# Decoder layer: self-attention, cross-attention and table-quantised feed-forward over eight batches

A Trainium2 kernel in raw Bass, and a series of changes to it. Each change is traced through the code, then its result is given.

Each engine runs its own instruction queue inside one block, and semaphores order all sharing between queues. In the self-attention stage every batch takes `SUB` = 24 steps, three positions for each of eight key-value units. The tensor queue issues `scores`, a slice of an earlier batch's output projection, `turn_probs` three steps behind and `weighted` five behind. The vector queue finds maxima and inverses, copies position 1 of each unit into the four-slot `probT`, copies each finished unit from `OBANK` to `att`, and adds projection groups from `WBANK` into `y1`. The scalar queue computes exponentials, copies the other positions and splits `att` into high parts, while the Pool queue scales probabilities and computes the inverse deviations.

## The inputs

The reference program's inputs, by name, type and shape:

~~~text
x: float32 [8, 256, 1024]
ctx_4096: float32 [8, 256, 1024]
L0_attn_w_qkv: float32 [1024, 1536]
L0_attn_w_o: float32 [1024, 1024]
L0_xattn_Wq: float32 [1024, 1024]
L0_xattn_bq: float32 [1024]
L0_xattn_Wk: float32 [1024, 1024]
L0_xattn_bk: float32 [1024]
L0_ffn_qweight: int32 [8, 1024, 32]
L0_ffn_lut4: float32 [1024, 16]
L0_ffn_lut8: float32 [1024, 256]
L0_ffn_bias: float32 [1024]
~~~

## The kernel

This version passes the check below. Parts that the changes do not touch are left out, as marked.

~~~python
import math
from contextlib import ExitStack
import numpy as np
import concourse.bass as bass
from concourse import mybir
F32, F32R, I32 = mybir.dt.float32, mybir.dt.float32r, mybir.dt.int32
ALU, ACT, AX = mybir.AluOpType, mybir.ActivationFunctionType, mybir.AxisListType
P = 128
BATCH, SEQ, D = 8, 256, 1024
TOK = BATCH * SEQ
TILES = TOK // P
KT = D // P
HEADS, KVH, HD = 32, 8, 32
REP = HEADS // KVH
KCOLS = KVH * HD
QKV = HEADS * HD + 2 * KCOLS
ROPE = HEADS * HD + KCOLS
RB = ROPE // P
BANK = 512
SLOTS = 4
EPS = 1e-5
MASKED = -1e30
BITS, LEVELS = 4, 16
GROUP = 512
GT = GROUP // P
GROUPS = TOK // GROUP
PICKS = 15
ACC_USES = KT + 1 + 2 * GT
CROSS_SCALE = 1.0 / math.sqrt(D)
# ... lines 30 to 35 left out
def decoder_layer(nc, x, ctx_in, w_qkv, w_o, wq, bq, wk, bk, qweight, lut4, bias, rope, out):
    qk_scr = nc.dram_tensor("qk_scr", (2, ROPE, TOK), F32, kind="Internal").ap()
    v_scr = nc.dram_tensor("v_scr", (TOK, KCOLS), F32, kind="Internal").ap()
    x1_scr = nc.dram_tensor("x1_scr", (TOK, D), F32, kind="Internal").ap()
    x2_scr = nc.dram_tensor("x2_scr", (TOK, D), F32, kind="Internal").ap()
    f_scr = nc.dram_tensor("f_scr", (2, D, D), F32, kind="Internal").ap()
# ... lines 42 to 44 left out
    with top:
        def area():
            stack = ExitStack()
            def sb(name, shape, dt=F32):
                return stack.enter_context(nc.sbuf_tensor(name, shape, dt))
            return stack, sb
        def parts(stack, name, shape):
            hi = stack.enter_context(nc.sbuf_tensor(f"{name}_hi", shape, F32R))
            with nc.sbuf_tensor(f"{name}_in", shape, F32) as whole:
                pass
            return hi, stack.enter_context(nc.sbuf_tensor(f"{name}_lo", shape, F32R)), whole
        def sem(name):
            return top.enter_context(nc.semaphore(name))
        def sems(name, n):
            return [sem(f"{name}{i}") for i in range(n)]
        bank = [top.enter_context(nc.psum_tensor(f"bank{i}", [P, BANK], F32)) for i in range(8)]
        def const(name, shape, dt=F32):
            return top.enter_context(nc.sbuf_tensor(name, shape, dt))
# ... lines 63 to 115 left out
        for name, shape in (("pad_wq", [P, 2, KT, D]), ("pad_ctx", [P, GT, D])):
            a3_wk.enter_context(nc.sbuf_tensor(name, shape, F32))
# ... lines 118 to 133 left out
        x2T_hi, x2T_lo = sb("x2T_hi", [P, 2, KT, P], F32R), sb("x2T_lo", [P, 2, KT, P], F32R)
        y3 = sb("y3", [P, 2, D])
        bias_bc = sb("bias_bc", [P, D])
        st3, mv3, rv3 = sb("st3", [P, 2, 2, 6]), sb("mv3", [P, 2, 2]), sb("rv3", [P, 2, 2])
        a5.close()
        consts_step, consts_done, tab_ld = sem("consts_step"), sem("consts_done"), sem("tab_ld")
        w_ld, x_ld = sems("w_ld", KT), sems("x_ld", 2)
        w_hi_ready, w_lo_ready = sem("w_hi_ready"), sem("w_lo_ready")
        xps_ready, xT_hi_ready, xT_lo_ready = sem("xps_ready"), sem("xT_hi_ready"), sem("xT_lo_ready")
        qkv_done, raw_ready, cos_done, sin_done, turned_ready = (
            sems("qkv_done", 3), sems("raw_ready", 3), sems("cos_done", 3), sems("sin_done", 3), sems("turned_ready", 3))
        qps_ready, qT_hi_ready, qT_lo_ready = sems("qps_ready", 3), sem("qT_hi_ready"), sem("qT_lo_ready")
        qhi_st, qlo_st, v_stored = sem("qhi_st"), sem("qlo_st"), sems("v_stored", 2)
        planes_ld, lut_ld, bits_ready, lutx_ready, pick_step = (
            sem("planes_ld"), sem("lut_ld"), sem("bits_ready"), sem("lutx_ready"), sem("pick_step"))
        fps_ready, f_hi_ready, f_lo_ready, f_stored = sem("fps_ready"), sem("f_hi_ready"), sem("f_lo_ready"), sem("f_stored")
        wo_ld, wo_hi_ready, wo_lo_ready = sem("wo_ld"), sem("wo_hi_ready"), sem("wo_lo_ready")
        wq_ld, wq_hi_ready, wq_lo_ready = sem("wq_ld"), sem("wq_hi_ready"), sem("wq_lo_ready")
        unit_ld, s_done, nmax_ready, exp_done, rinv_ready, prob_ready = (
            sems("unit_ld", SLOTS), sem("s_done"), sem("nmax_ready"), sem("exp_done"), sem("rinv_ready"), sem("prob_ready"))
        pT_done, pT_act, pT_dve, pv_done, att_ready, att_hi_ready, att_lo_ready = (
            sem("pT_done"), sem("pT_act"), sem("pT_dve"), sem("pv_done"), sem("att_ready"), sem("att_hi_ready"),
            sem("att_lo_ready"))
        wo_done, wo_pair, y1_part, y1_stats, y1_mv, y1_var, y1_rstd, y1_ready = (
            sem("wo_done"), sem("wo_pair"), sem("y1_part"), sem("y1_stats"), sem("y1_mv"), sem("y1_var"), sem("y1_rstd"), sem("y1_ready"))
        y1_ld, x1_stored = sems("y1_ld", 2), sems("x1_stored", 2)
        wk_ld, b_ld, wk_hi_ready, wk_lo_ready = sems("wk_ld", 2), sem("b_ld"), sem("wk_hi_ready"), sem("wk_lo_ready")
        sel0_ready, bhi_ready, blo_ready, bprod_ready, bpart_ready, bA_done, bA_ready, cps_done, cD_ready = (
            sem("sel0_ready"), sem("bhi_ready"), sem("blo_ready"), sem("bprod_ready"), sem("bpart_ready"), sem("bA_done"),
            sem("bA_ready"), sem("cps_done"), sem("cD_ready"))
        m_done, m_hi_ready, m_lo_ready, u_done, ucol_ready, uhi_ready, upad_ready = (
            sem("m_done"), sem("m_hi_ready"), sem("m_lo_ready"), sem("u_done"), sem("ucol_ready"), sem("uhi_ready"),
            sem("upad_ready"))
        ctx_ld, x1_ld = sems("ctx_ld", 2), sems("x1_ld", GT)
        cps_ready, cps_free, cT_hi_ready = sem("cps_ready"), sem("cps_free"), sem("cT_hi_ready")
        x1ps_ready, x1ps_free, x1T_hi_ready = sem("x1ps_ready"), sem("x1ps_free"), sem("x1T_hi_ready")
        acc_done, acc_free, k_hi_ready, d_hi_ready = sem("acc_done"), sem("acc_free"), sem("k_hi_ready"), sem("d_hi_ready")
        s2_main, s2_done, nmax2_raw, nmax2_ready, exp2_done, rinv2_ready, p2T_done, p2T_ready = (
            sem("s2_main"), sem("s2_done"), sem("nmax2_raw"), sem("nmax2_ready"), sem("exp2_done"), sem("rinv2_ready"),
            sem("p2T_done"), sem("p2T_ready"))
        y2_stats, y2_mv, y2_var, y2_rstd, y2_ready, x2_stored = (
            sem("y2_stats"), sem("y2_mv"), sem("y2_var"), sem("y2_rstd"), sem("y2_ready"), sems("x2_stored", GT))
        f_ld, bias_ld, x2_ld = sem("f_ld"), sem("bias_ld"), sems("x2_ld", 2)
        x2ps_ready, x2T_hi_ready, x2T_lo_ready, x2b_ready, ffn_done = (
            sem("x2ps_ready"), sem("x2T_hi_ready"), sem("x2T_lo_ready"), sem("x2b_ready"), sem("ffn_done"))
        y3_part, y3_stats, y3_mv, y3_var, y3_rstd, y3_ready, out_stored = (
            sem("y3_part"), sem("y3_stats"), sem("y3_mv"), sem("y3_var"), sem("y3_rstd"), sem("y3_ready"),
            sems("out_stored", 2))
        CHUNK_BANK = (bank[0], bank[1], bank[2])
        XPS = (bank[3], bank[4])
        QPS = (bank[5], bank[6], bank[7])
        QBLK = ((0, 4), (4, 8), (8, 10))
        PIECE = (((0, 256, 0), (256, 512, 1)), ((512, 1024, 1),), ((1024, 1280, 1),))
        SUB = 3 * KVH
        LAG = 3
        PV_LAG = LAG + 2
        OUT_LAG = PV_LAG + 0
        SBANK = (bank[0], bank[1], bank[2])
        TBANK = (bank[3], bank[4])
        OBANK = bank[5]
        WBANK = (bank[6], bank[7])
        WO_STEP = 2
        ADD_STEP = {13: (1, 0), 14: (1, 1), 20: (1, 2), 2: (2, 3)}
        RSTD_STEP = {14: (1, 0), 2: (2, 1)}
        NORM_STEP = {16: (1, 0), 4: (2, 1)}
        SPLIT_STEP = {22: (0, 0), 23: (0, 1), 1: (1, 2), 5: (1, 3)}
        Q_TAIL_STEP, F_TAIL_STEP = 2, 8
        WQ_STEP = 10
        def heads_of(pos):
            return (0, 1) if pos == 0 else (2, 3) if pos == 1 else (0, 1, 2, 3)
        def probT_used(b, k):
            return 2 * (KVH * b + k // 3) - (2 if k % 3 == 0 else 1)
        def keys_of(pos):
            return 2 * P if pos < 2 else P
        CPS, X1PS, ACC, SPS = (bank[0], bank[1]), (bank[2], bank[3]), (bank[4], bank[5]), (bank[6], bank[7])
        ROW_SUM = KT - 1
        def key_use(it):
            return it - 1 if it else ACC_USES - 3
        def att_use(t, half, last):
            return KT + 2 * t + half + (1 if t == GT - 1 and not last else 0)
        def use_of(g, i):
            return ACC_USES * g + i + 1
        def acc_bank(a, i):
            return ACC[use_of(a, i) % 2]
        X2PS, YPS = (bank[2], bank[3]), (bank[0], bank[1])
        block = top.enter_context(nc.Block())
        def wait(eng, s, value):
            if not (isinstance(value, int) and value <= 0):
                eng.wait_ge(s, value)
        def wait_alone(eng, s, value):
            wait(eng, s, value)
            eng.nop(nofuse=True)
        @block.sync
        def _(sp):
            def load_x(n, slot):
                sp.dma_start(x_st[:, slot, :], xt[bass.ds(n * P, P), :]).then_inc(x_ld[slot], 16)
            def load_planes(b):
                sp.dma_start(planes[:, :, :], qweight[0:BITS, bass.ds(b * P, P), :].rearrange("q o w -> o q w"))\
                  .then_inc(planes_ld, 16)
            def load_lut(b):
                sp.dma_start(lut[:, :], lut4[bass.ds(b * P, P), :]).then_inc(lut_ld, 16)
            load_x(0, 0)
            for kt in range(KT):
                rows = w_qkv[kt * P:(kt + 1) * P, :]
                sp.dma_start(w_in[:, kt, KCOLS:ROPE], rows[:, 0:HEADS * HD]).then_inc(w_ld[kt], 16)
                ends = w_in[:, kt, :].rearrange("p (s c) -> p s c", c=KCOLS)[:, 0:QKV // KCOLS:QKV // KCOLS - 1, :]
                sp.dma_start(ends, rows[:, HEADS * HD:QKV].rearrange("p (s c) -> p s c", c=KCOLS))\
                  .then_inc(w_ld[kt], 16)
                if kt == 1:
                    load_x(1, 1)
            sp.dma_start(tab[:, :, :, :], rope.rearrange("(j p) t c -> p j t c", p=P)).then_inc(tab_ld, 16)
            load_planes(0)
            load_lut(0)
            for i, v in enumerate((bq, bk)):
                with nc.allow_non_contiguous_dma(reason="two short vectors, once"):
                    sp.dma_start(b_raw[:, i, :], v.rearrange("(t p) -> p t", p=P)).then_inc(b_ld, 16)
            sp.wait_ge(xps_ready, 2)
            load_x(2, 0)
            def store_q(n):
                for i, (t, ready, count, stored) in enumerate(((qT_hi, qT_hi_ready, 3, qhi_st), (qT_lo, qT_lo_ready, 3, qlo_st))):
                    wait_alone(sp, ready, count * n + count)
                    sp.dma_start(qk_scr[i].rearrange("(c p) s -> p c s", p=P)[:, :, bass.ds(n * P, P)],
                                 t[:, :, :].bitcast(F32)).then_inc(stored, 16)
            def store_f(b):
                sp.wait_ge(f_lo_ready, 2 * b + 2)
                for i in range(2):
                    sp.dma_start(f_scr[i].rearrange("(k p) o -> p k o", p=P)[:, :, bass.ds(b * P, P)],
                                 f_out[i].bitcast(F32).rearrange("p (k o) -> p k o", o=P)).then_inc(f_stored, 16)
# ... lines 262 to 308 left out
            def load_y1(b, st):
                if not isinstance(b, int) or b:
                    sp.wait_ge(x1_stored[st], 16 * b)
                sp.dma_start(y1[:, st, :], xt[bass.ds(b * SEQ + st * P, P), :]).then_inc(y1_ld[st], 16)
            def store_x1(b, st):
                sp.wait_ge(y1_ready, 2 * b + st + 1)
                sp.dma_start(x1_scr[bass.ds(b * SEQ + st * P, P), :], y1[:, st, :]).then_inc(x1_stored[st], 16)
# ... lines 316 to 330 left out
            def stage2_batch(b, age, last):
                load_unit(b, 2)
                load_unit(b, 3)
                if age >= 2:
                    store_x1(b - 2, 1)
                load_unit(b, 4)
                if age >= 2:
                    load_y1(b - 1, 1)
                for unit in range(5, KVH):
                    load_unit(b, unit)
                store_x1(b - 1, 0)
                if not last:
                    load_unit(b + 1, 0)
                load_y1(b, 0)
                if not last:
                    load_unit(b + 1, 1)
# ... lines 347 to 350 left out
            def load_wk(m):
                wait(sp, u_done, m - 1)
                sp.dma_start(wk_in[:, m % 2, :, :], wk[:, m * P:(m + 1) * P].rearrange("(t p) c -> p t c", p=P))\
                  .then_inc(wk_ld[m % 2], 16)
            def load_ctx(g, a):
                for t in range(GT):
                    sp.dma_start(ctx_st[:, a, t, :], cx[bass.ds(g * GROUP + t * P, P), :]).then_inc(ctx_ld[a], 16)
            def load_x1(g, t):
                if not isinstance(g, int) or g:
                    sp.wait_ge(x2_stored[t], 16 * g)
                sp.dma_start(x1_st[:, t, :], x1_scr[bass.ds(g * GROUP + t * P, P), :]).then_inc(x1_ld[t], 16)
            def store_x2(g, t):
                sp.wait_ge(y2_ready, GT * g + t + 1)
                sp.dma_start(x2_scr[bass.ds(g * GROUP + t * P, P), :], x1_st[:, t, :]).then_inc(x2_stored[t], 16)
# ... lines 365 to 398 left out
            def next_ctx(g, a):
                sp.wait_ge(acc_done, use_of(g, att_use(GT - 1, 1, False)) + 1)
                load_ctx(g + 2, a)
# ... lines 402 to 424 left out
        def _(pe):
            def product(o, l_hi, l_lo, r_hi, r_lo, first, last):
                nc.tensor.matmul(o, l_hi, r_hi, start=first, stop=False)
                nc.tensor.matmul(o, l_hi, r_lo, start=False, stop=False)
                return nc.tensor.matmul(o, l_lo, r_hi, start=False, stop=last)
# ... lines 430 to 442 left out
            def turn_f(b, banks=XPS):
                pe.wait_ge(pick_step, PICKS * b + PICKS)
                turn(pick[0][:, :].bitcast(F32), banks, fps_ready)
# ... lines 446 to 448 left out
                    def qkv(c, kt):
                        return product(CHUNK_BANK[c][:, :], xT_hi[:, j, kt, :], xT_lo[:, j, kt, :],
                                       w_hi[:, kt, c * BANK:(c + 1) * BANK], w_lo[:, kt, c * BANK:(c + 1) * BANK],
                                       kt == 0, kt == KT - 1)
# ... lines 453 to 491 left out
            def scores(b, k):
                u, pos, unit = SUB * b + k, k % 3, k // 3
                slot, o = unit % SLOTS, SBANK[pos]
                if pos == 0:
# ... lines 496 to 507 left out
            def turn_probs(b, k):
                u, pos = SUB * b + k, k % 3
                pe.wait_ge(prob_ready, u + 1)
                taken(b, k - 2)
# ... lines 512 to 517 left out
            def taken(b, k):
                if isinstance(b, int) and SUB * b + k < 0:
                    return
                unit, pos = KVH * b + k // 3, k % 3
                if pos == 1:
                    pe.wait_ge(pT_dve, unit + 1)
                else:
                    pe.wait_ge(pT_act, 2 * unit + (1 if pos == 0 else 2))
            def weighted(b, k):
                pos, unit = k % 3, k // 3
                if pos == 0:
                    return
                taken(b, k - 1)
                taken(b, k)
                v = vv[unit % SLOTS]
                if pos == 1:
                    wait(pe, att_ready, KVH * b + unit)
                    for t in range(2):
                        for h in range(REP):
                            src = probT[:, (k - 1 + h // 2) % 4, (2 * t + h % 2) * P:(2 * t + h % 2 + 1) * P]
                            mm = nc.tensor.matmul(OBANK[HD * h:HD * (h + 1), P:2 * P], v[:, t, :], src,
                                                  start=t == 0, stop=t == 1, skip_group_check=True)
                else:
                    for h in range(REP):
                        mm = nc.tensor.matmul(OBANK[HD * h:HD * (h + 1), 0:P], v[:, 0, :],
                                              probT[:, k % 4, h * P:(h + 1) * P], start=True, stop=True,
                                              skip_group_check=True)
                mm.then_inc(pv_done, 1)
            WO = [(g, kt, ps) for kts in (range(KT - 2), range(KT - 2, KT)) for g in (0, 1) for kt in kts for ps in range(3)]
            WO += [(g, kt, ps) for g in (2, 3) for kt in range(KT) for ps in range(3)]
            def project(b, part):
                for g, kt, ps in part:
                    st, half = g // 2, g % 2
                    o = WBANK[g % 2]
                    if kt == 0 and ps == 0:
                        wait(pe, y1_part, 4 * b + g - 1)
                    if g == 0 and kt % 2 == 0 and ps == 0:
                        pe.wait_ge(att_lo_ready, 4 * b + kt // 2 + 1)
                    if g == 0 and ps == 0:
                        pe.wait_ge(wo_lo_ready, kt + 1)
                    lt = att_lo if ps == 2 else att_hi
                    rt = wo_lo if ps == 1 else wo_hi
                    mm = nc.tensor.matmul(o[:, :], lt[:, kt, st * P:(st + 1) * P], rt[:, kt, half * BANK:(half + 1) * BANK],
                                          start=kt == 0 and ps == 0, stop=kt == KT - 1 and ps == 2)
                    if kt == KT - 1 and ps == 2:
                        mm.then_inc(wo_done, 1)
                    elif g == 3 and kt % 2 and ps == 2:
                        mm.then_inc(wo_pair, 1)
            def project_step(b, k, age):
                i = k - WO_STEP
                part = WO[len(WO) * (i % SUB) // SUB:len(WO) * (i % SUB + 1) // SUB]
                if i >= 0 and age >= 1:
                    project(b - 1, part)
                if i < 0 and age >= 2:
                    project(b - 2, part)
            def stage2_batch(b, age):
                for k in range(SUB):
                    scores(b, k)
                    project_step(b, k, age)
                    if age == 0 and k == Q_TAIL_STEP:
                        turn_q(TILES - 1, 2)
                    if age == 0 and k == F_TAIL_STEP:
                        pe.wait_ge(qT_lo_ready, 3 * TILES)
                        turn_f(BATCH - 1, WBANK)
                    if age or k >= LAG:
                        late(b, k - LAG, turn_probs)
                    if age or k >= PV_LAG:
                        late(b, k - PV_LAG, weighted)
            def late(b, k, what):
                what(b - 1, k + SUB) if k < 0 else what(b, k)
            stage2_batch(0, 0)
            stage2_batch(1, 1)
            with pe.Fori(2, BATCH) as b:
                stage2_batch(b, 2)
            for k in range(PV_LAG):
                if k < LAG:
                    late(BATCH, k - LAG, turn_probs)
                late(BATCH, k - PV_LAG, weighted)
                if k < WO_STEP:
                    project_step(BATCH, k, 2)
            project(BATCH - 1, WO)
            pe.wait_ge(bpart_ready, 1)
            pe.wait_ge(sel0_ready, 2)
            pe.wait_ge(att_ready, KVH * BATCH)
            nc.tensor.matmul(OBANK[:, 0:1], sel0[:, :], b_part[:, :], start=True, stop=True).then_inc(cps_done, 1)
            def fold(m, slot):
                pe.wait_ge(wk_lo_ready, m + 1)
                for half in range(2):
                    wait(pe, m_lo_ready, 2 * m + half - 3)
                    for dt in range(KT):
                        mm = product(bank[2 * slot + half][:, :], wk_hi[:, slot, dt, :], wk_lo[:, slot, dt, :],
                                     wq_hi[:, dt, half * BANK:(half + 1) * BANK],
                                     wq_lo[:, dt, half * BANK:(half + 1) * BANK], dt == 0, dt == KT - 1)
                    mm.then_inc(m_done, 1)
                if isinstance(m, int) and m == 0:
                    pe.wait_ge(y1_part, 4 * BATCH)
                wait(pe, ucol_ready, m)
                for dt in range(KT):
                    nc.tensor.matmul(bank[6][:, 0:2], wk_hi[:, slot, dt, :], b_hl[:, 0, dt, :], start=dt == 0, stop=False)
                    mm = nc.tensor.matmul(bank[6][:, 0:2], wk_lo[:, slot, dt, :], b_hl[:, 0, dt, :], start=False,
                                          stop=dt == KT - 1)
                mm.then_inc(u_done, 1)
            pe.wait_ge(blo_ready, 1)
            pe.wait_ge(wq_lo_ready, KT)
            fold(0, 0)
            for it in range(KT):
                for dt in range(KT):
                    o = bank[7][:, 2 * it:2 * it + 2]
                    nc.tensor.matmul(o, wq_hi[:, dt, it * P:(it + 1) * P], b_hl[:, 1, dt, :], start=dt == 0, stop=False)
                    mm = nc.tensor.matmul(o, wq_lo[:, dt, it * P:(it + 1) * P], b_hl[:, 1, dt, :], start=False,
                                          stop=dt == KT - 1)
            mm.then_inc(bA_done, 1)
            fold(1, 1)
            with pe.Fori(1, KT // 2) as m2:
                fold(2 * m2, 0)
                fold(2 * m2 + 1, 1)
            def turn_ctx(g, a, kt):
                if kt == 0:
                    pe.wait_ge(ctx_ld[a], GT * 8 * (g - a + 2))
                pe.wait_ge(cps_free, KT * g + kt + 1)
                for t in range(GT):
                    mm = nc.tensor.transpose(CPS[kt % 2][:, t * P:(t + 1) * P], ctx_st[:, a, t, kt * P:(kt + 1) * P], ident[:, :])
                mm.then_inc(cps_ready, 1)
            def turn_x1(g, t):
                pe.wait_ge(x1_ld[t], 16 * g + 16)
                for h in range(2):
                    pe.wait_ge(x1ps_free, 2 * (GT * g + t) + h + 1)
                    for i in range(4):
                        kt = 4 * h + i
                        mm = nc.tensor.transpose(X1PS[h][:, i * P:(i + 1) * P], x1_st[:, t, kt * P:(kt + 1) * P], ident[:, :])
                    mm.then_inc(x1ps_ready, 1)
            def acc_wait(g, i):
                pe.wait_ge(acc_free, use_of(g, i) + 1)
# ... lines 651 to 697 left out
                def ahead(kt):
                    if not last:
                        turn_ctx(g + 1, 1 - a, kt)
# ... lines 701 to 771 left out
        def _(act):
            nc.scalar.preload_act_table(ACT.Exp)
            def copy(o, i):
                return nc.scalar.activation(o, i, ACT.Copy)
            def tile_high(banks, dst, first, ready, done):
                for h in range(2):
                    act.wait_ge(ready, first + h + 1)
                    copy(dst[:, 4 * h:4 * h + 4, :].rearrange("p k s -> p (k s)"), banks[h][:, :]).then_inc(done, 1)
            def x_high(n, slot):
                tile_high(XPS, xT_hi[:, slot, :, :], 2 * n, xps_ready, xT_hi_ready)
# ... lines 782 to 787 left out
            def f_high(b, banks=XPS):
                for h in range(2):
                    act.wait_ge(fps_ready, 2 * b + h + 1)
                    copy(f_out[0][:, h * BANK:(h + 1) * BANK], banks[h][:, :]).then_inc(f_hi_ready, 1)
# ... lines 792 to 826 left out
            def exponent(b, k):
                u, pos = SUB * b + k, k % 3
                act.wait_ge(nmax_ready, u + 1)
                wait(act, pT_done, u - 3)
# ... lines 831 to 836 left out
            def probs_out(b, k):
                u, pos = SUB * b + k, k % 3
                if pos == 1:
                    return
                act.wait_ge(pT_done, u + 1)
                wait(act, pv_done, probT_used(b, k))
                copy(probT[:, k % 4, :], TBANK[k % 2][:, :]).then_inc(pT_act, 1)
            def att_high(b, pair):
# ... lines 845 to 849 left out
                copy(att_hi[:, 2 * pair:2 * pair + 2, :].rearrange("p k s -> p (k s)"),
                     att[:, 2 * pair:2 * pair + 2, :].rearrange("p k s -> p (k s)")).then_inc(att_hi_ready, 1)
            def late(b, k, what):
                what(b - 1, k + SUB) if k < 0 else what(b, k)
            def wq_high(dt):
                one = lambda w: w[:, bass.ds(dt, 1), :]
                copy(one(wq_hi), one(wq_in)).then_inc(wq_hi_ready, 1)
            def stage2_batch(b, age):
                for k in range(SUB):
                    if age == 0:
                        if k >= LAG:
                            probs_out(b, k - LAG)
                        exponent(b, k)
                    else:
                        exponent(b, k)
                        late(b, k - LAG, probs_out)
                    if k in SPLIT_STEP and SPLIT_STEP[k][0] <= age:
                        att_high(b - SPLIT_STEP[k][0], SPLIT_STEP[k][1])
                    if age == 0 and k == Q_TAIL_STEP:
                        q_high(TILES - 1, 2)
                    if age == 0 and k == F_TAIL_STEP:
                        f_high(BATCH - 1, WBANK)
                    if age == 0 and k > KT and k % 2:
                        kt = (k - KT) // 2
                        act.wait_ge(wo_ld, 16 * KT)
                        copy(wo_hi[:, kt, :], wo_in[:, kt, :]).then_inc(wo_hi_ready, 1)
                    if age and k == WQ_STEP:
                        act.wait_ge(wq_ld, 16 * KT)
                        wq_high(b - 1)
            stage2_batch(0, 0)
            stage2_batch(1, 1)
            with act.Fori(2, BATCH) as b:
                stage2_batch(b, 2)
            for k in range(SUB - LAG, SUB):
                probs_out(BATCH - 1, k)
            for pair in (2, 3):
# ... lines 886 to 889 left out
            def wk_high(m, slot, uses):
                act.wait_ge(wk_ld[slot], 16 * uses)
                copy(wk_hi[:, slot, :, :], wk_in[:, slot, :, :]).then_inc(wk_hi_ready, 1)
# ... lines 893 to 911 left out
            def ctx_high(g, kt):
                act.wait_ge(cps_ready, KT * g + kt + 1)
                copy(cT_hi[:, kt, :], CPS[kt % 2][:, :]).then_inc(cT_hi_ready, 1)
            def key_high(g, a, it):
                act.wait_ge(acc_done, use_of(g, key_use(it)) + 1)
                nc.scalar.activation(k_hi[:, it, :], acc_bank(a, key_use(it))[:, :], ACT.Identity, bias=bA[:, it:it + 1])\
                    .then_inc(k_hi_ready, 1)
            def x1_high(g, t):
                if t:
                    act.wait_ge(s2_main, GT * g + t)
                tile_high(X1PS, x1T_hi, 2 * (GT * g + t), x1ps_ready, x1T_hi_ready)
            def exponent2(g, t):
                act.wait_ge(nmax2_ready, GT * g + t + 1)
                nc.scalar.activation(pc[:, t % 2, :], SPS[t % 2][:, 0:SEQ], ACT.Exp, bias=nm2[:, t, 1:2],
                                     scale=CROSS_SCALE, accum_out=rs2[:, t:t + 1]).then_inc(exp2_done, 1)
            def probs_out2(g, t):
                act.wait_ge(p2T_done, GT * g + t + 1)
                copy(pcT[:, t % 2, :, :].rearrange("p i s -> p (i s)"), SPS[t % 2][:, SEQ:2 * SEQ]).then_inc(p2T_ready, 1)
            def cross_group(g, a, last):
                def ahead(kt):
                    if not last:
                        ctx_high(g + 1, kt)
# ... lines 934 to 970 left out
            def x2_high(n, slot):
                tile_high(X2PS, x2T_hi[:, slot, :, :], 2 * n, x2ps_ready, x2T_hi_ready)
# ... lines 973 to 978 left out
        def _(dve):
            def low(o, i, hi):
                return nc.vector.tensor_tensor(o, i, hi.bitcast(F32), ALU.subtract)
# ... lines 982 to 987 left out
            def x_low(n, slot):
                tile_low(XPS, xT_hi[:, slot, :, :], xT_lo[:, slot, :, :], 2 * n, xT_hi_ready, xT_lo_ready)
# ... lines 990 to 996 left out
            def f_low(b, banks=XPS):
                for h in range(2):
                    dve.wait_ge(f_hi_ready, 2 * b + h + 1)
                    cols = slice(h * BANK, (h + 1) * BANK)
                    low(f_out[1][:, cols], banks[h][:, :], f_out[0][:, cols]).then_inc(f_lo_ready, 1)
# ... lines 1002 to 1011 left out
            A, B, C, T = pick
# ... lines 1013 to 1048 left out
                    def go():
                        wait_alone(dve, pick_step, PICKS * b + at)
                        nc.vector.copy_predicated(o[:, :], bits[:, bit, :], other[:, :]).then_inc(pick_step, 1)
# ... lines 1052 to 1088 left out
            def maxima(b, k):
                u, pos = SUB * b + k, k % 3
                dve.wait_ge(s_done, u + 1)
                wait(dve, exp_done, u - 3)
                n, keys = len(heads_of(pos)), keys_of(pos)
                nc.vector.tensor_reduce(nmax[:, k % 4, 0:n], SBANK[pos][:, :].rearrange("p (h t) -> p h t", t=keys),
                                        axis=AX.X, op=ALU.max, negate=True).then_inc(nmax_ready, 1)
            def inverse(b, k):
                u, n = SUB * b + k, len(heads_of(k % 3))
                dve.wait_ge(exp_done, u + 1)
                wait(dve, prob_ready, u - 3)
                nc.vector.reciprocal(rinv[:, k % 4, 0:n], rsum[:, k % 4, 0:n]).then_inc(rinv_ready, 1)
            def probs_out(b, k):
                u, pos = SUB * b + k, k % 3
                if pos == 1:
                    dve.wait_ge(pT_done, u + 1)
                    wait(dve, pv_done, probT_used(b, k))
                    nc.vector.tensor_copy(probT[:, k % 4, :], TBANK[k % 2][:, :]).then_inc(pT_dve, 1)
            def out_unit(b, k, behind):
                unit = k // 3
                if k % 3 == 2:
                    dve.wait_ge(pv_done, 2 * (KVH * b + unit + 1))
                    if behind:
                        dve.wait_ge(att_hi_ready, 4 * (b - 1) + unit // 2 + 1)
                    nc.vector.tensor_copy(att[:, unit, :], OBANK[:, 0:SEQ]).then_inc(att_ready, 1)
            def att_low(b, pair):
                dve.wait_ge(att_hi_ready, 4 * b + pair + 1)
                flat = lambda w: w[:, 2 * pair:2 * pair + 2, :].rearrange("p k s -> p (k s)")
                low(flat(att_lo), flat(att), flat(att_hi)).then_inc(att_lo_ready, 1)
            def add_part(b, g):
                st, half = g // 2, g % 2
                cols = slice(half * BANK, (half + 1) * BANK)
                dve.wait_ge(wo_done, 4 * b + g + 1)
                if half == 0:
                    dve.wait_ge(y1_ld[st], 16 * b + 16)
                nc.vector.tensor_tensor(y1[:, st, cols], WBANK[g % 2][:, :], y1[:, st, cols], ALU.add).then_inc(y1_part, 1)
                dve.wait_ge(y1_part, 4 * b + g + 1)
                nc.vector.bn_stats(st1[:, st, half, :], y1[:, st, cols]).then_inc(y1_stats, 1)
                if half == 1:
                    wait_alone(dve, y1_stats, 4 * b + g + 1)
                    nc.vector.bn_aggr(mv1[:, st, :], st1[:, st, :, :].rearrange("p h s -> p (h s)")).then_inc(y1_mv, 1)
                    dve.wait_ge(y1_mv, 2 * b + st + 1)
                    nc.vector.tensor_scalar_add(rs1[:, st, 0:1], mv1[:, st, 1:2], EPS).then_inc(y1_var, 1)
            def normalise(b, st):
                dve.wait_ge(y1_rstd, 2 * b + st + 1)
                nc.vector.tensor_scalar(y1[:, st, :], y1[:, st, :], mv1[:, st, 0:1], rs1[:, st, 1:2], ALU.subtract,
                                        ALU.mult).then_inc(y1_ready, 1)
            def late(b, k, what, *more):
                what(b - 1, k + SUB, *more) if k < 0 else what(b, k, *more)
            def wq_low(dt):
                one = lambda w: w[:, bass.ds(dt, 1), :]
                dve.wait_ge(wq_hi_ready, dt + 1)
                low(one(wq_lo), one(wq_in), one(wq_hi)).then_inc(wq_lo_ready, 1)
            def stage2_batch(b, age):
                for k in range(SUB):
                    maxima(b, k)
                    if age or k >= 1:
                        late(b, k - 1, inverse)
                    if k in ADD_STEP and ADD_STEP[k][0] <= age:
                        add_part(b - ADD_STEP[k][0], ADD_STEP[k][1])
                    if age or k >= LAG:
                        late(b, k - LAG, probs_out)
                    if k >= OUT_LAG:
                        out_unit(b, k - OUT_LAG, age > 0)
                    elif age:
                        out_unit(b - 1, k - OUT_LAG + SUB, False)
                    if k in SPLIT_STEP and SPLIT_STEP[k][0] <= age:
                        att_low(b - SPLIT_STEP[k][0], SPLIT_STEP[k][1])
                    if age == 0 and k == Q_TAIL_STEP:
                        q_low(TILES - 1, 2)
                        for j in range(2):
                            dve.wait_ge(v_stored[j], 16 * BATCH)
                    if age == 0 and 3 <= k < 3 + len(last_picks):
                        last_picks[k - 3]()
                    if age == 0 and k == F_TAIL_STEP:
                        f_low(BATCH - 1, WBANK)
                    if age == 0 and k > KT and k % 2:
                        kt = (k - KT) // 2
                        dve.wait_ge(wo_hi_ready, kt + 1)
                        low(wo_lo[:, kt, :], wo_in[:, kt, :], wo_hi[:, kt, :]).then_inc(wo_lo_ready, 1)
                    if age and k == WQ_STEP:
                        wq_low(b - 1)
                    if k in NORM_STEP and NORM_STEP[k][0] <= age:
                        normalise(b - NORM_STEP[k][0], NORM_STEP[k][1])
            stage2_batch(0, 0)
            stage2_batch(1, 1)
            with dve.Fori(2, BATCH) as b:
                stage2_batch(b, 2)
            inverse(BATCH - 1, SUB - 1)
            for k in range(SUB, SUB + OUT_LAG):
                if k - LAG < SUB:
                    probs_out(BATCH - 1, k - LAG)
                out_unit(BATCH - 1, k - OUT_LAG, True)
            for pair in (2, 3):
                att_low(BATCH - 1, pair)
            add_part(BATCH - 2, 3)
            normalise(BATCH - 2, 1)
            wq_low(KT - 1)
            dve.wait_ge(b_ld, 32)
            nc.vector.tensor_tensor(b_prod[:, :], b_raw[:, 0, :], b_raw[:, 1, :], ALU.mult).then_inc(bprod_ready, 1)
            dve.wait_ge(bhi_ready, 1)
            low(b_hl[:, :, :, 1], b_raw[:, :, :], b_hl[:, :, :, 0]).then_inc(blo_ready, 1)
            dve.wait_ge(bprod_ready, 1)
            nc.vector.tensor_reduce(b_part[:, :], b_prod[:, :], axis=AX.X, op=ALU.add).then_inc(bpart_ready, 1)
            def wk_low(m, slot):
                dve.wait_ge(wk_hi_ready, m + 1)
                low(wk_lo[:, slot, :, :], wk_in[:, slot, :, :], wk_hi[:, slot, :, :]).then_inc(wk_lo_ready, 1)
            def m_low(m, slot):
                for half in range(2):
                    dve.wait_ge(m_hi_ready, 2 * m + half + 1)
                    row = lambda w: w[:, bass.ds(m, 1), half * BANK:(half + 1) * BANK]
                    low(row(m_lo), bank[2 * slot + half][:, :].unsqueeze(1), row(m_hi)).then_inc(m_lo_ready, 1)
                dve.wait_ge(u_done, m + 1)
                nc.vector.tensor_reduce(u_col[:, bass.ds(m, 1)], bank[6][:, 0:2], axis=AX.X, op=ALU.add)\
                    .then_inc(ucol_ready, 1)
            wk_low(0, 0)
            wk_low(1, 1)
            for g in range(4):
                add_part(BATCH - 1, g)
                if g % 2:
                    normalise(BATCH - 1, g // 2)
            m_low(0, 0)
            dve.wait_ge(bA_done, 1)
            nc.vector.tensor_reduce(bA[:, :], bank[7][:, 0:2 * KT].rearrange("p (t i) -> p t i", i=2), axis=AX.X, op=ALU.add)\
                .then_inc(bA_ready, 1)
            wk_low(2, 0)
            m_low(1, 1)
            wk_low(3, 1)
            with dve.Fori(1, KT // 2 - 1) as m2:
                m_low(2 * m2, 0)
                wk_low(2 * m2 + 2, 0)
                m_low(2 * m2 + 1, 1)
                wk_low(2 * m2 + 3, 1)
            m_low(KT - 2, 0)
            m_low(KT - 1, 1)
            dve.wait_ge(uhi_ready, 1)
            low(u_pad[:, :, 1], u_col[:, :], u_pad[:, :, 0]).then_inc(upad_ready, 1)
            def ctx_low(g, kt):
                dve.wait_ge(cT_hi_ready, KT * g + kt + 1)
                low(cT_lo[:, kt, :], CPS[kt % 2][:, :], cT_hi[:, kt, :]).then_inc(cps_free, 1)
            def block_low(o, sums, bias_col, hi):
                return nc.vector.scalar_tensor_tensor(out=o, in0=sums, scalar=bias_col, in1=hi.bitcast(F32), op0=ALU.add,
                                                      op1=ALU.subtract)
            def key_low(g, a, it):
                dve.wait_ge(k_hi_ready, KT * g + (it if it else KT) + 1)
                block_low(k_lo[:, it, :], acc_bank(a, key_use(it))[:, :], bA[:, it:it + 1], k_hi[:, it, :]).then_inc(acc_free, 1)
            def x1_low(g, t):
                flat = lambda w, h: w[:, 4 * h:4 * h + 4, :].rearrange("p k s -> p (k s)")
# ... lines 1237 to 1260 left out
            def normalise2(g, t):
                dve.wait_ge(y2_rstd, GT * g + t + 1)
                nc.vector.tensor_scalar(x1_st[:, t, :], x1_st[:, t, :], mv2[:, t, 0:1], rv2[:, t, 1:2], ALU.subtract,
                                        ALU.mult).then_inc(y2_ready, 1)
            def cross_group(g, a, last):
                def ahead(kt):
                    if not last:
                        ctx_low(g + 1, kt)
# ... lines 1269 to 1312 left out
            def x2_low(n, slot):
                tile_low(X2PS, x2T_hi[:, slot, :, :], x2T_lo[:, slot, :, :], 2 * n, x2T_hi_ready, x2T_lo_ready)
# ... lines 1315 to 1341 left out
        def _(pool):
# ... lines 1343 to 1385 left out
            def rstd1(b, st):
                pool.wait_ge(y1_var, 2 * b + st + 1)
                nc.gpsimd.tensor_tensor(rs1[:, st, 1:2], rs1[:, st, 0:1], neg_half[:, :], ALU.pow).then_inc(y1_rstd, 1)
            def scale_probs(b, k):
                u, pos = SUB * b + k, k % 3
                n, keys = len(heads_of(pos)), keys_of(pos)
                pool.wait_ge(rinv_ready, u + 1)
# ... lines 1393 to 1395 left out
            def stage2_batch(b, age):
                for k in range(SUB):
                    if k in RSTD_STEP and RSTD_STEP[k][0] <= age:
                        rstd1(b - RSTD_STEP[k][0], RSTD_STEP[k][1])
                    scale_probs(b, k)
# ... lines 1401 to 1419 left out
def kernel(x, ctx_4096, L0_attn_w_qkv, L0_attn_w_o, L0_xattn_Wq, L0_xattn_bq, L0_xattn_Wk, L0_xattn_bk, L0_ffn_qweight,
# ... lines 1421 to 1428 left out
    aps = {name: nc.dram_tensor(name, a.shape, mybir.dt.from_np(a.dtype), kind="ExternalInput").ap()
           for name, a in arrays.items()}
    out = nc.dram_tensor("out", (BATCH, SEQ, D), F32, kind="ExternalOutput").ap()
# ... lines 1432 to 1435 left out
~~~

## The check

Each version is built for the chip and then run in the instruction-level simulator with its race detector on. The run must end, and the outputs must be finite and agree with the reference within bounds. A version can fail by a data race (a PSUM bank conflict among them), a semaphore race, a deadlock, NaN or inf, wrong values, a read of memory that it has not written, or a refusal by the build. The simulator fills memory that was never written with NaN and refuses most reads of bytes that still belong to an earlier tile.

## Change 1, to the kernel above

~~~diff
--- before.py
+++ after.py
@@ -186,8 +186,6 @@
         PIECE = (((0, 256, 0), (256, 512, 1)), ((512, 1024, 1),), ((1024, 1280, 1),))
         SUB = 3 * KVH
         LAG = 3
-        PV_LAG = LAG + 2
-        OUT_LAG = PV_LAG + 0
         SBANK = (bank[0], bank[1], bank[2])
         TBANK = (bank[3], bank[4])
         OBANK = bank[5]
@@ -581,18 +579,18 @@
                         turn_f(BATCH - 1, WBANK)
                     if age or k >= LAG:
                         late(b, k - LAG, turn_probs)
-                    if age or k >= PV_LAG:
-                        late(b, k - PV_LAG, weighted)
+                    if age or k >= LAG + 1:
+                        late(b, k - LAG - 1, weighted)
             def late(b, k, what):
                 what(b - 1, k + SUB) if k < 0 else what(b, k)
             stage2_batch(0, 0)
             stage2_batch(1, 1)
             with pe.Fori(2, BATCH) as b:
                 stage2_batch(b, 2)
-            for k in range(PV_LAG):
+            for k in range(LAG + 1):
                 if k < LAG:
                     late(BATCH, k - LAG, turn_probs)
-                late(BATCH, k - PV_LAG, weighted)
+                late(BATCH, k - LAG - 1, weighted)
                 if k < WO_STEP:
                     project_step(BATCH, k, 2)
             project(BATCH - 1, WO)
@@ -1144,14 +1142,12 @@
                     maxima(b, k)
                     if age or k >= 1:
                         late(b, k - 1, inverse)
-                    if k in ADD_STEP and ADD_STEP[k][0] <= age:
-                        add_part(b - ADD_STEP[k][0], ADD_STEP[k][1])
                     if age or k >= LAG:
                         late(b, k - LAG, probs_out)
-                    if k >= OUT_LAG:
-                        out_unit(b, k - OUT_LAG, age > 0)
+                    if k >= LAG + 1:
+                        out_unit(b, k - LAG - 1, age > 0)
                     elif age:
-                        out_unit(b - 1, k - OUT_LAG + SUB, False)
+                        out_unit(b - 1, k - LAG - 1 + SUB, False)
                     if k in SPLIT_STEP and SPLIT_STEP[k][0] <= age:
                         att_low(b - SPLIT_STEP[k][0], SPLIT_STEP[k][1])
                     if age == 0 and k == Q_TAIL_STEP:
@@ -1168,6 +1164,8 @@
                         low(wo_lo[:, kt, :], wo_in[:, kt, :], wo_hi[:, kt, :]).then_inc(wo_lo_ready, 1)
                     if age and k == WQ_STEP:
                         wq_low(b - 1)
+                    if k in ADD_STEP and ADD_STEP[k][0] <= age:
+                        add_part(b - ADD_STEP[k][0], ADD_STEP[k][1])
                     if k in NORM_STEP and NORM_STEP[k][0] <= age:
                         normalise(b - NORM_STEP[k][0], NORM_STEP[k][1])
             stage2_batch(0, 0)
@@ -1175,10 +1173,10 @@
             with dve.Fori(2, BATCH) as b:
                 stage2_batch(b, 2)
             inverse(BATCH - 1, SUB - 1)
-            for k in range(SUB, SUB + OUT_LAG):
+            for k in range(SUB, SUB + LAG + 1):
                 if k - LAG < SUB:
                     probs_out(BATCH - 1, k - LAG)
-                out_unit(BATCH - 1, k - OUT_LAG, True)
+                out_unit(BATCH - 1, k - LAG - 1, True)
             for pair in (2, 3):
                 att_low(BATCH - 1, pair)
             add_part(BATCH - 2, 3)
~~~

The change moves `weighted` on the tensor queue and `out_unit` on the vector queue from five steps behind `scores` to four, tails included, and issues `add_part` later in its step. Two things are to be checked: whether `weighted` reads each `probT` slot only after `probs_out` has filled it, and whether every `y1_part` wait in `project` is met by an `add_part` that can be reached.

`weighted` calls `taken(b, k - 1)` and `taken(b, k)` before it reads `probT`. `taken` awaits `pT_dve` at `unit + 1` or `pT_act` at `2 * unit` plus 1 or 2, and each `probs_out` copy adds one. The counts name positions, not steps, so at four steps behind every read still follows its fill. Refills await `probT_used`: position 10 needs 2(8b+3)-1, raised by `weighted` of position 7, issued at step 11. Position p of kind 1 also awaits `att_ready` from `out_unit` of p-2, vector step p+2 against tensor step p+4. The batch loops end at position 19 and the tails take 20 to 23.

`project_step` takes four of 96 `WO` entries per step. Group 2 starts at step 14 and awaits the add of vector step 13, which stands behind `probs_out` of position 10, turned at tensor step 13. Group 3, at step 20, awaits the add of step 14. The next batch's groups 0 and 1, at steps 2 and 6, await the adds of steps 20 and 2. Each add needs only tensor work issued before the wait, so each is reached.

Verdict: it passes the check.

Result: the version passed the check.

## Change 2, to the kernel above

~~~diff
--- before.py
+++ after.py
@@ -196,7 +196,7 @@
         ADD_STEP = {13: (1, 0), 14: (1, 1), 20: (1, 2), 2: (2, 3)}
         RSTD_STEP = {14: (1, 0), 2: (2, 1)}
         NORM_STEP = {16: (1, 0), 4: (2, 1)}
-        SPLIT_STEP = {22: (0, 0), 23: (0, 1), 1: (1, 2), 5: (1, 3)}
+        SPLIT_STEP = {22: (0, 0), 23: (0, 1), 1: (1, 2), 6: (1, 3)}
         Q_TAIL_STEP, F_TAIL_STEP = 2, 8
         WQ_STEP = 10
         def heads_of(pos):
@@ -1144,8 +1144,6 @@
                     maxima(b, k)
                     if age or k >= 1:
                         late(b, k - 1, inverse)
-                    if k in ADD_STEP and ADD_STEP[k][0] <= age:
-                        add_part(b - ADD_STEP[k][0], ADD_STEP[k][1])
                     if age or k >= LAG:
                         late(b, k - LAG, probs_out)
                     if k >= OUT_LAG:
@@ -1168,6 +1166,8 @@
                         low(wo_lo[:, kt, :], wo_in[:, kt, :], wo_hi[:, kt, :]).then_inc(wo_lo_ready, 1)
                     if age and k == WQ_STEP:
                         wq_low(b - 1)
+                    if k in ADD_STEP and ADD_STEP[k][0] <= age:
+                        add_part(b - ADD_STEP[k][0], ADD_STEP[k][1])
                     if k in NORM_STEP and NORM_STEP[k][0] <= age:
                         normalise(b - NORM_STEP[k][0], NORM_STEP[k][1])
             stage2_batch(0, 0)
~~~

The change runs `att_high` and `att_low` for the last pair at step 6 instead of 5, and issues `add_part` after `out_unit`, `att_low` and `wq_low`. Two things are to be checked: whether `att_lo_ready` reaches the count `project` waits for without a cycle between queues, and whether `add_part` at its new place still raises `y1_part` and `y1_var` for `project` and `rstd1`.

Group 0 reaches `kt` 6 at `WO` entry 36, tensor step 11, and there awaits `att_lo_ready` for pair 3. `out_unit` copies units 6 and 7 at vector steps 1 and 4 (positions 20 and 23, five behind). `att_low` at step 6 waits for `att_hi_ready` from scalar step 6. There `exponent` awaits the `maxima` that opens vector step 6, and `probs_out` of position 3 awaits a turn issued at tensor step 6. All of this lies before tensor step 11, so the wait is met without a circle.

At vector step 13 `add_part` now follows `probs_out` of position 10 and `out_unit` of position 8. Both depend on tensor step 13, while group 2 first awaits `y1_part` at step 14. At steps 14, 20 and 2 the vector queue has no `probs_out` or `out_unit` work, since those positions are of other kinds. Groups 1 and 3 raise `y1_var` at steps 14 and 2. `rstd1` holds Pool at those steps, but the vector queue's `inverse` there asks Pool for only `u - 3` scaled positions, all earlier on Pool. Both counts are raised in time.

Verdict: it passes the check.

Result: the version passed the check.

## Change 3, on top of change 2

~~~diff
--- before.py
+++ after.py
@@ -589,10 +589,10 @@
             stage2_batch(1, 1)
             with pe.Fori(2, BATCH) as b:
                 stage2_batch(b, 2)
-            for k in range(PV_LAG):
+            for k in range(LAG + 1):
                 if k < LAG:
                     late(BATCH, k - LAG, turn_probs)
-                late(BATCH, k - PV_LAG, weighted)
+                late(BATCH, k - LAG - 1, weighted)
                 if k < WO_STEP:
                     project_step(BATCH, k, 2)
             project(BATCH - 1, WO)
~~~

The change shortens the tensor queue's closing loop to `LAG + 1` passes and calls `weighted` there at `k - LAG - 1`, while the batch loop keeps `PV_LAG`. Two things are to be checked: whether the batch loop and closing loop together give `weighted` every position of the last batch that has work, and whether `pv_done` reaches the counts that `out_unit` and `probs_out` await.

In the batch loop `weighted` runs at `k - PV_LAG`, so step 23 of batch 7 handles position 18. The closing loop's passes 0 to 3 call it at `k - LAG - 1`, which gives positions 20, 21, 22 and 23. Position 19 falls between them. 19 % 3 is 1, so it is the first half of unit 6: it would fill `OBANK` columns `P:2 * P` and add one to `pv_done`. A position with work is lost.

Units through 5 of batch 7 bring `pv_done` to 2 * 62 = 124, and position 20 brings it to 125. `probs_out` of position 22 needs exactly 125 and passes. Then `out_unit` of position 20 awaits 2 * (56 + 6 + 1) = 126.

The next `pv_done` increment belongs to `weighted` of position 22, which first awaits `att_ready` 56 + 7 = 63. The count stands at 62, and the 63rd comes from that same `out_unit`. The tensor queue waits for the vector queue and the vector queue for the tensor queue, so neither moves. Unit 6's unwritten columns are a second fault, but the copy that would read them never starts.

Verdict: it deadlocks.

Result: the version deadlocked.

~~~text
DeadlockException: Deadlock detected!
simulate(): machine quiescent with 40 timeline(s) still parked — deadlock:
  core 0 I-3266: parked on DeviceAcquire { device: Engine { engine: PE, component: WAIT_STAGE }, role: OTHER, parts: DeviceParts { mask: 65535, mode: 0 } }
  core 0 I-3266: parked on SemWait { wait: SyncWait { sync_type: semaphore, id: 170, ant_name: Some("att_ready"), wait_mode: sem_ge_imm, wait_value: Some(63), wait_reg: None }, receive_overhead_ns: 29 }
  core 0 I-3267: parked on DeviceAcquire { device: Engine { engine: PE, component: WAIT_STAGE }, role: OTHER, parts: DeviceParts { mask: 65535, mode: 0 } }
  core 0 I-3268: parked on DeviceAcquire { device: Engine { engine: PE, component: WAIT_STAGE }, role: OTHER, parts: DeviceParts { mask: 65535, mode: 0 } }
[cut]
~~~

## Change 4, to the kernel above

~~~diff
--- before.py
+++ after.py
@@ -187,7 +187,7 @@
         SUB = 3 * KVH
         LAG = 3
         PV_LAG = LAG + 2
-        OUT_LAG = PV_LAG + 0
+        OUT_LAG = PV_LAG + 1
         SBANK = (bank[0], bank[1], bank[2])
         TBANK = (bank[3], bank[4])
         OBANK = bank[5]
@@ -1144,8 +1144,6 @@
                     maxima(b, k)
                     if age or k >= 1:
                         late(b, k - 1, inverse)
-                    if k in ADD_STEP and ADD_STEP[k][0] <= age:
-                        add_part(b - ADD_STEP[k][0], ADD_STEP[k][1])
                     if age or k >= LAG:
                         late(b, k - LAG, probs_out)
                     if k >= OUT_LAG:
@@ -1168,6 +1166,8 @@
                         low(wo_lo[:, kt, :], wo_in[:, kt, :], wo_hi[:, kt, :]).then_inc(wo_lo_ready, 1)
                     if age and k == WQ_STEP:
                         wq_low(b - 1)
+                    if k in ADD_STEP and ADD_STEP[k][0] <= age:
+                        add_part(b - ADD_STEP[k][0], ADD_STEP[k][1])
                     if k in NORM_STEP and NORM_STEP[k][0] <= age:
                         normalise(b - NORM_STEP[k][0], NORM_STEP[k][1])
             stage2_batch(0, 0)
@@ -1175,10 +1175,10 @@
             with dve.Fori(2, BATCH) as b:
                 stage2_batch(b, 2)
             inverse(BATCH - 1, SUB - 1)
-            for k in range(SUB, SUB + OUT_LAG):
+            for k in range(SUB, SUB + LAG + 1):
                 if k - LAG < SUB:
                     probs_out(BATCH - 1, k - LAG)
-                out_unit(BATCH - 1, k - OUT_LAG, True)
+                out_unit(BATCH - 1, k - LAG - 1, True)
             for pair in (2, 3):
                 att_low(BATCH - 1, pair)
             add_part(BATCH - 2, 3)
~~~

The change puts `out_unit` six steps behind in the batch loop and four in the vector queue's closing loop, and issues `add_part` later in its step. Two things are to be checked: whether the two loops together copy every unit of the last batch from `OBANK` to `att` exactly once, and whether `att_ready` advances in time for `weighted` and `att_high` without a circular wait.

With `OUT_LAG` 6, step 23 of the last batch handles position 17, so the loop copies units 0 to 5 at steps 8, 11, 14, 17, 20 and 23. The closing loop runs `k` from 24 to 27 at `k - LAG - 1`, positions 20 to 23. Positions 18 and 19 appear in neither, but `if k % 3 == 2:` gives them no work. Units 6 and 7 are copied at `k` 24 and 27, so all eight are copied once.

`weighted` of position p, kind 1, is issued at tensor step p+5 and awaits `out_unit` of p-2, now vector step p+4. That copy awaits `pv_done` from tensor step p+3, which is earlier. Unit 7 of the batch before is copied at vector step 5, the step of pair 3's split. In that step `out_unit` stands ahead of `att_low`, so the copy `att_high` reads is never behind the wait for `att_hi_ready`. In the closing loops, `out_unit` of 20 awaits `pv_done` 126 from tensor pass 1, which needs no later vector pass. `weighted` of 22, in pass 3, then finds `att_ready` 63. `add_part` at step 13 follows `probs_out` of 10, turned at tensor step 13, and `project` awaits it at step 14. At steps 14, 20 and 2 it follows `out_unit` of 8, 14 and 20, which await the tensor step before, while `project` awaits those adds at steps 20, 2 and 6. No circle forms.

Verdict: it passes the check.

Result: the version passed the check.

## Change 5, on top of change 4

~~~diff
--- before.py
+++ after.py
@@ -187,7 +187,7 @@
         SUB = 3 * KVH
         LAG = 3
         PV_LAG = LAG + 2
-        OUT_LAG = PV_LAG + 1
+        OUT_LAG = PV_LAG + 0
         SBANK = (bank[0], bank[1], bank[2])
         TBANK = (bank[3], bank[4])
         OBANK = bank[5]
@@ -196,7 +196,7 @@
         ADD_STEP = {13: (1, 0), 14: (1, 1), 20: (1, 2), 2: (2, 3)}
         RSTD_STEP = {14: (1, 0), 2: (2, 1)}
         NORM_STEP = {16: (1, 0), 4: (2, 1)}
-        SPLIT_STEP = {22: (0, 0), 23: (0, 1), 1: (1, 2), 5: (1, 3)}
+        SPLIT_STEP = {22: (0, 0), 23: (0, 1), 1: (1, 2), 6: (1, 3)}
         Q_TAIL_STEP, F_TAIL_STEP = 2, 8
         WQ_STEP = 10
         def heads_of(pos):
~~~

The change sets `OUT_LAG` back to `PV_LAG` and moves the last pair's `att_high` and `att_low` to step 6, leaving the vector queue's closing loop at `LAG + 1`. Two things are to be checked: whether `att_lo_ready` for the last pair arrives before `project` needs it, and whether `out_unit` handles every unit of the last batch exactly once across the batch and closing loops.

`project` awaits `att_lo_ready` for pair 3 at `kt` 6 of group 0. That is `WO` entry 36, and at four entries per step from `WO_STEP` 2 it falls in tensor step 11. Units 6 and 7 are copied at vector steps 1 and 4, and `att_high` and `att_low` follow at step 6. Vector step 6 opens with the `maxima` that scalar step 6's `exponent` awaits, and the scalar `probs_out` there awaits position 3, turned at tensor step 6. So the split depends on no tensor step beyond 6, and step 11 finds its count.

With `OUT_LAG` 5 the loop's last call is for position 18, and units 0 to 5 end at positions 2 to 17. The closing `k` of 24 to 27 gives positions 20 to 23. Position 19 is skipped, but 19 % 3 is 1 and `out_unit` acts only on 2. Units 6 and 7 are copied once each. The first awaits `pv_done` 126, from `weighted` of 20 in tensor pass 1. That copy makes `att_ready` 63, and `pT_dve` 64 follows at `k` 25; `weighted` of 22 awaits both in pass 3.

Verdict: it passes the check.

Result: the version passed the check.

## Change 6, on top of change 5

~~~diff
--- before.py
+++ after.py
@@ -196,7 +196,7 @@
         ADD_STEP = {13: (1, 0), 14: (1, 1), 20: (1, 2), 2: (2, 3)}
         RSTD_STEP = {14: (1, 0), 2: (2, 1)}
         NORM_STEP = {16: (1, 0), 4: (2, 1)}
-        SPLIT_STEP = {22: (0, 0), 23: (0, 1), 1: (1, 2), 6: (1, 3)}
+        SPLIT_STEP = {22: (0, 0), 23: (0, 1), 1: (1, 2), 5: (1, 3)}
         Q_TAIL_STEP, F_TAIL_STEP = 2, 8
         WQ_STEP = 10
         def heads_of(pos):
@@ -1144,6 +1144,8 @@
                     maxima(b, k)
                     if age or k >= 1:
                         late(b, k - 1, inverse)
+                    if k in ADD_STEP and ADD_STEP[k][0] <= age:
+                        add_part(b - ADD_STEP[k][0], ADD_STEP[k][1])
                     if age or k >= LAG:
                         late(b, k - LAG, probs_out)
                     if k >= OUT_LAG:
@@ -1166,8 +1168,6 @@
                         low(wo_lo[:, kt, :], wo_in[:, kt, :], wo_hi[:, kt, :]).then_inc(wo_lo_ready, 1)
                     if age and k == WQ_STEP:
                         wq_low(b - 1)
-                    if k in ADD_STEP and ADD_STEP[k][0] <= age:
-                        add_part(b - ADD_STEP[k][0], ADD_STEP[k][1])
                     if k in NORM_STEP and NORM_STEP[k][0] <= age:
                         normalise(b - NORM_STEP[k][0], NORM_STEP[k][1])
             stage2_batch(0, 0)
~~~

The change returns the last pair's split to step 5 and `add_part` to its place before `probs_out`, keeping the vector queue's closing loop at `LAG + 1` passes. Two things are to be checked: whether the step from `OUT_LAG` to `LAG + 1` leaves no unit without its `out_unit`, and whether `add_part` can wait on `wo_done` ahead of `probs_out` without a circular wait.

In the batch loop `out_unit` runs at `k - OUT_LAG`, 5 behind, and step 23 takes position 18. The closing `k` values 24 to 27 take positions 20, 21, 22 and 23. Only position 19 is passed over; it is kind 1, and the body stands under `if k % 3 == 2:`. Units 0 to 5 finish in the loop and units 6 and 7 at `k` 24 and 27, so none is left out. `probs_out` of position 22 comes at `k` 25. The copy before it awaits `weighted` of 20, which awaits the fills of positions 19 and 20, not that of 22.

`add_part` at vector step 13 awaits group 0's last entry, 41, in tensor step 12, where `project_step` precedes `weighted`. By then `weighted` has been issued through position 6, needing `probs_out` and `out_unit` from vector step 7. Steps 14 and 20 await entries 47 and 71, tensor steps 13 and 19; the last `weighted` before each needs vector steps 10 and 16. Step 2 awaits entry 95 in tensor step 1, which needs vector step 22 of the batch before. Each need is earlier on the vector queue, so no circle forms.

Verdict: it passes the check.

Result: the version passed the check.
